# A change to a kernel

A Trainium2 kernel in Tile for eight cores. Each change is traced through the code before it is run; then its result is given, and at the end why.

## The inputs

From the reference program:

~~~python
kernel_name = 'mk_conv_seq_d2_conv_nhwc768_r2_0c302d'
~~~

The reference program's inputs, by name, type and shape, before any split over the cores:

~~~text
x: bfloat16 [4, 45, 90, 384]
L0_conv_w1: bfloat16 [2, 8, 48, 48]
L0_conv_b1: bfloat16 [2, 8, 48]
L0_conv_w2: bfloat16 [2, 8, 48, 48]
L0_conv_b2: bfloat16 [2, 8, 48]
L1_conv_w1: bfloat16 [2, 8, 48, 48]
L1_conv_b1: bfloat16 [2, 8, 48]
L1_conv_w2: bfloat16 [2, 8, 48, 48]
L1_conv_b2: bfloat16 [2, 8, 48]
~~~

## The kernel

This version passes the check below. Lines that stand in the diff are not repeated here, as marked.

~~~python
import numpy as np
import ml_dtypes
import concourse.bass as bass
from concourse import mybir
from concourse.replica_groups import (
    CoreAddress,
    get_dma_mask_from_physical,
    logical_to_physical_core_id,
)
BF = mybir.dt.bfloat16
F32 = mybir.dt.float32
ALU = mybir.AluOpType
ACT = mybir.ActivationFunctionType
B, H, W, C = 4, 45, 90, 384
CB = 48
KW = 23
KWP = 24
NH = 12
KP = 32
HS = 7
ROWS = (7, 7, 7, 7, 4, 4, 4, 5)
START = (0, 7, 14, 21, 28, 32, 36, 40)
LAM = 0.01
CORES = 8
NI = CORES * 2 * HS
def input_shard_spec():
    ax = ("core_a", "core_b", "hbm")
    spec = {}
    for layer in ("L0", "L1"):
        spec[f"{layer}_conv_w1"] = (None, ax, None, None)
        spec[f"{layer}_conv_w2"] = (None, ax, None, None)
        spec[f"{layer}_conv_b1"] = (None, ax, None)
        spec[f"{layer}_conv_b2"] = (None, ax, None)
    return spec
def _constants():
    cols = {}
    parts = []
    at = 0
    def add(name, m):
        nonlocal at
        m = np.asarray(m, np.float64)
        full = np.zeros((128, m.shape[1]))
        full[: m.shape[0]] = m
        cols[name] = (at, m.shape[0], m.shape[1])
        parts.append(full)
        at += m.shape[1]
    w = np.arange(W)[:, None]
    k = np.arange(KWP)[None, :]
    ang = 2 * np.pi * w * k / W
    live = (k < KW).astype(float)
    add("fw", np.concatenate([np.cos(ang) * live, -np.sin(ang) * live, np.zeros((W, 16))], 1) / np.sqrt(W))
    h = np.arange(H)
    kh = np.arange(H) - 22
    th = 2 * np.pi * np.outer(h, kh) / H
    c, s = np.cos(th) / np.sqrt(H), np.sin(th) / np.sqrt(H)
    bhr = np.zeros((2, H, 2, 2, H))
    bhi = np.zeros((2, H, 2, 2, H))
    for b in range(2):
        bhr[b, :, b, 0], bhr[b, :, b, 1] = c, -s
        bhi[b, :, b, 0], bhi[b, :, b, 1] = s, c
    add("bhr", bhr.reshape(2 * H, 4 * H))
    add("bhi", bhi.reshape(2 * H, 4 * H))
    early = at
    for name in ("fi",):
        m = np.zeros((2, H, 2, CORES, HS))
        for r in range(CORES):
            for i in range(HS):
                hh = START[r] + i
                if 0 <= hh < H:
                    t = 2 * np.pi * kh * hh / H
                    cc, ss = np.cos(t) / np.sqrt(H), np.sin(t) / np.sqrt(H)
                    m[0, :, 0, r, i], m[1, :, 0, r, i] = cc, -ss
                    m[0, :, 1, r, i], m[1, :, 1, r, i] = ss, cc
        add(name, m.reshape(2 * H, CORES * 2 * HS))
    kk = np.arange(KW)
    amp = np.where(kk == 0, 1.0, 2.0) / np.sqrt(W)
    t = 2 * np.pi * np.outer(kk, np.arange(W)) / W
    fin = np.zeros((2, KP, 2, 2, W))
    for j in range(2):
        fin[0, :KW, j, j] = amp[:, None] * np.cos(t)
        fin[1, :KW, j, j] = -amp[:, None] * np.sin(t)
    add("fin", fin.reshape(128, 2 * W))
    add("eye", np.eye(96))
    one = np.zeros((2, NH, 3, H))
    one[0, :, 1] = 1
    one[1, :, 2] = 1
    add("one", one.reshape(2, NH * 3 * H))
    table = np.concatenate(parts, 1).astype(np.float32).astype(ml_dtypes.bfloat16)
    return table, cols, early
# ... lines 90 to 137 stand in the diff
    x, out = ins["x"], outs[0]
    table, cols, early = _constants()
    ncol = table.shape[1]
    table_d = nc.inline_tensor(table, name="dft_tables")
    pid = nc.sync.partition_id()
    with (
        tc.sbuf_pool(name="const", bufs=1) as cp,
        tc.sbuf_pool(name="big", bufs=1) as bp,
        tc.sbuf_pool(name="work", bufs=2) as wp,
        tc.psum_pool(name="ps", bufs=1) as pp,
    ):
# ... lines 149 to 156 stand in the diff
            for n, img in enumerate(FRONT[f]):
                nc.sync.dma_start(
                    out=xs[f][:, n * H : n * H + H],
                    in_=x[img].rearrange("h w c -> w h c")[:, :, bass.ds(pid * CB, CB)],
                )
        load_x(0)
# ... lines 163 to 170 stand in the diff
            return cst[:, a : a + n]
        W10, W10N, W20, W1R, W1I, W1IN, W2R, W2I = range(8)
        o1s = [bp.tile([128, NH, 3, H], BF, name=f"o1_{i}") for i in range(2)]
        brow = cp.tile([4, 2, CB], BF, name="brow")
        for par in range(2):
            sl = slice(par * CB, (par + 1) * CB)
# ... lines 177 to 182 stand in the diff
        for par in range(2):
            sl = slice(par * CB, (par + 1) * CB)
            nc.gpsimd.dma_start(out=wst[sl, W1R : W1I + 1, sl], in_=ins["L1_conv_w1"].rearrange("r n i o -> i (r n) o"))
        for par in range(2):
            sl = slice(par * CB, (par + 1) * CB)
            nc.gpsimd.dma_start(out=wst[sl, W2R : W2I + 1, sl], in_=ins["L1_conv_w2"].rearrange("r n i o -> i (r n) o"))
        nc.gpsimd.dma_start(out=wst[96:98, W2R, 0:CB], in_=ins["L1_conv_b2"][:, 0])
        for t in o1s:
            nc.gpsimd.dma_start(
# ... lines 192 to 199 stand in the diff
        hids = [bp.tile([128, NH * H], BF, name=f"hid{i}") for i in range(2)]
        Xs = [bp.tile([128, NH, H], BF, name=f"X{i}") for i in range(2)]
        zt = [bp.tile([2 * H, 2 * KWP, CB], BF, name=f"z{i}") for i in range(2)]
        zt.append(zt[0])
        for i in range(2):
            nc.vector.memset(ss[i][:, :, KW:], 0.0)
            nc.vector.memset(t0s[i][:], 0.0)
            for t in (pqs[i], hids[i], Xs[i]):
                nc.gpsimd.memset(t[96:128], 0.0)
        Vs = [bp.tile([128, 2, CORES, HS * NH], BF, name=f"V{i}") for i in range(B)]
        Us = [bp.tile([128, 2, CORES, HS, NH], BF, name=f"U{i}") for i in range(2)]
        rbuf = [bp.tile([W, H - HS, C], BF, name=f"rc{i}") for i in range(B - 1)]
        recv = [[rbuf[i % (B - 1)][:, START[r] - HS : START[r] - HS + ROWS[r]] for r in range(1, CORES)] for i in range(B)]
        xrs = [bp.tile([W, HS, C], BF, name=f"xr{i}") for i in range(B)]
        xf = x.rearrange("b h w c -> (b h) w c")
        def least(n):
# ... lines 216 to 239 stand in the diff
                    tc.keep_in_program_order(nc.tensor.matmul(warm[:], lhsT=junk[:, 0:128], rhs=junk[:], start=True, stop=True))
            heat(11)
            def evac(e, out, in_):
                if e == "ACT":
                    nc.scalar.copy(out=out, in_=in_)
                else:
                    nc.vector.tensor_copy(out=out, in_=in_)
            def f_bpe(ps, e):
                nc.tensor.matmul(ps[0:96, 0, 0:4], lhsT=brow[:].rearrange("r a c -> r (a c)"), rhs=cc("eye")[0:4, 0:4], start=True, stop=True)
            def f_bias0(ps, e):
                nc.vector.tensor_copy(out=brow[:, 1], in_=brow[:, 0])
# ... lines 251 to 258 stand in the diff
                nc.vector.tensor_scalar(wst[0:96, W1IN], wst[0:96, W1I], -1.0, None, ALU.mult)
            fn["bias0"], fn["bpe"], fn["bias"], fn["wneg"] = f_bias0, f_bpe, f_bias, f_wneg
# ... lines 261 to 282 stand in the diff
                blk = FRONT[f].index(img)
                rows = H * len(FRONT[f])
                z = zt[f]
                pq, hid, t0, X, o1, s, U = pqs[b], hids[b], t0s[b], Xs[b], o1s[b], ss[b], Us[b]
                def add(name, g, func):
                    fn[f"{name}.{g}.{img}"] = func
                for g, (k0, k1) in enumerate(HGRP[img]):
                    def h(ps, e, k0=k0, k1=k1):
                        for i in range(k1 - k0):
                            kwh = k0 + i
                            o = ps[0:96, i // 4, 0:360].rearrange("p (q k h) -> p k q h", q=2, k=4)[:, i % 4]
                            for ri, nm in ((0, "bhr"), (1, "bhi")):
                                nc.tensor.matmul(
                                    o, lhsT=z[0:rows, ri * KWP + 2 * kwh : ri * KWP + 2 * kwh + 2, :].rearrange("p k c -> p (k c)"),
                                    rhs=cc(nm)[0:rows, blk * 90 : blk * 90 + 90].rearrange("p (q h) -> p q h", q=2),
                                    start=ri == 0, stop=ri == 1,
                                )
                    def hq(ps, e, k0=k0, k1=k1):
                        nb = (k1 - k0) // 4
                        src = ps[0:96, 0:nb, 0:360].rearrange("p a (q n) -> p a q n", q=2)
                        dst = pq[0:96, :, k0:k1].rearrange("p q (a k) h -> p a q (k h)", a=nb)
                        evac(e, dst, src)
                    add("h", g, h)
                    add("pq", g, hq)
                for g, (k0, k1) in enumerate(PARTS[img]):
                    na = 2 if k1 - k0 > 11 else 1
                    n = (k1 - k0) * H // na
                    ks = (k1 - k0) // na
                    def mm(ps, terms, k0=k0, na=na, n=n):
                        for t, (wi, src) in enumerate(terms):
                            for a in range(na):
                                c0 = k0 * H + a * n
                                nc.tensor.matmul(
                                    ps[0:96, a, 0:n], lhsT=wst[:, wi], rhs=src[:, c0 : c0 + n],
                                    start=t == 0, stop=t == len(terms) - 1,
                                )
                    def flat(t):
                        return t.rearrange("p k h -> p (k h)")
                    def l1(ps, e, mm=mm):
                        mm(ps, [(W10, flat(pq[:, 0])), (W10N, flat(pq[:, 1]))])
                    def l1e(ps, e, k0=k0, na=na, n=n):
                        nc.scalar.activation(
                            out=hid[0:96, k0 * H : k0 * H + na * n].rearrange("p (a n) -> p a n", a=na),
                            in_=ps[0:96, 0:na, 0:n], func=ACT.Relu, bias=bt[:, 0:1],
# ... lines 327 to 360 stand in the diff
                            mm(ps, [(W1R, Q), (W1I, Xf)] if q == 2 else [(W1IN, Q), (W1R, Xf)])
                        def l3e(ps, e, q=q, k0=k0, k1=k1, na=na, n=n):
                            nc.scalar.activation(
                                out=o1[0:96, k0:k1, q].rearrange("p (a k) h -> p a k h", a=na),
                                in_=ps[0:96, 0:na, 0:n].rearrange("p a (k h) -> p a k h", h=H),
                                func=ACT.Relu, bias=bt[:, 1 + q : 2 + q],
                            )
# ... lines 368 to 374 stand in the diff
                        for i in range(4):
                            kwh = 4 * g + i
                            cs = slice(i * 96, i * 96 + 96)
                            la = o1[:, kwh, 1:3].rearrange("p q h -> p (q h)")
                            lb = o1[:, kwh, 0:2].rearrange("p q h -> p (q h)")
# ... lines 380 to 405 stand in the diff
                uo = U[:].rearrange("p i r h q -> p (i r h) q")
                for g in range(2):
                    nb = 2 - g
                    def inv(ps, e, g=g, nb=nb):
                        for i in range(4 * nb):
                            nc.tensor.matmul(
                                ps[:, i // 4, (i % 4) * NI : (i % 4) * NI + NI], lhsT=sv[:, :, 8 * g + i], rhs=cc("fi")[0:90], start=True, stop=True
                            )
                    def ue(ps, e, g=g, nb=nb):
                        if img == B - 1 and g == 0:
                            nc.scalar.copy(out=rbuf[0][0:1, :, 0], in_=cst[0:1, 0 : H - HS])
                        evac(
                            e, uo[:, :, 8 * g : 8 * g + 4 * nb].rearrange("p n (a q) -> p a q n", a=nb),
                            ps[:, 0:nb, 0 : 4 * NI].rearrange("p a (q n) -> p a q n", n=NI),
                        )
                    add("inv", g, inv)
                    add("ue", g, ue)
                def send(ps, e):
                    V = Vs[img]
                    inc = 0
                    for j in range(2):
                        for i in range(2):
                            inc += col.remote_dma_broadcast_einops(
                                V[64 * i : 64 * i + 64, j], U[64 * j : 64 * j + 64, i].rearrange("p r h q -> p r (h q)"),
                                remote_sem=a2a[img], rearrange="R p S f -> S p R f",
                            )
                    col.wait_inc(a2a[img], inc, acquire=[V[:]])
                add("send", 0, send)
                V, xr = Vs[img], xrs[img]
                Vv = V[:].rearrange("p j r (h q) -> p r j h q", q=NH)
                fm = cc("fin").rearrange("p (j w) -> p j w", j=2)
                for g in range(4):
                    eye = OUT[img][g] == "ACT"
                    rw = slice(2 * g, min(2 * g + 2, HS))
                    nr = rw.stop - rw.start
                    def o(ps, e, g=g, eye=eye, nr=nr):
                        for j in range(2):
                            for a in range(nr):
                                dst = ps[0:90, a, 0:384].rearrange("p (r d j q) -> p r d j q", r=CORES, d=2, j=2)[:, :, :, j]
                                nc.tensor.matmul(dst, lhsT=fm[:, j], rhs=Vv[:, :, :, 2 * g + a], start=j == 0 or not eye, stop=not eye)
# ... lines 446 to 457 stand in the diff
                    def run(ps, e):
                        for arm in tc.SwitchCoreId([mybir.EngineType.Pool], n=128):
                            r = arm.logical % CORES
                            base = arm.logical - r
                            root = logical_to_physical_core_id(base, 0)
                            for q, lo, hi, sem in pieces:
                                if q == r:
                                    addr = CoreAddress.from_physical(root)
                                    col.remote_dma(
                                        recv[img][r - 1][:, lo:hi], xr[:, lo:hi], remote_sem=gat[img][sem],
                                        dma_engine_mask=get_dma_mask_from_physical(arm.pa.phys, root), pid=addr.pnc, routing_id=addr.rid,
                                    )
                                elif r == 0:
                                    m = get_dma_mask_from_physical(logical_to_physical_core_id(base + q, 0), root)
                                    col.wait_inc(gat[img][sem], m.bit_count(), acquire=[recv[img][q - 1][:, lo:hi]])
                        for q, lo, hi in own + tuple(p[:3] for p in pieces):
                            src = xr if q == 0 else recv[img][q - 1]
                            nc.sync.dma_start(
                                out=out[img, START[q] + lo : START[q] + hi].rearrange("h w c -> w h c"), in_=src[:, lo:hi], cond=pid == 0
                            )
                    return run
                add("ga", 0, gather(tuple((q, 0, 4, q - 1) for q in (1, 2, 3)), ((0, 0, 4),)))
                add("ga", 1, gather(tuple((q, 4, 7, q + 2) for q in (1, 2, 3)), ((0, 4, 7),)))
                add("gb", 0, gather(tuple((q, 0, ROWS[q], q + 2) for q in (4, 5, 6, 7)), ()))
            for f in range(3):
                front(f)
            for img in range(B):
                middle(img)
            banks = {}
            for line in ORDER.split():
                name, e, cls, uses = line.split(":")
# ... lines 489 to 494 stand in the diff
~~~

## The check

Each version is built for the chip and then run in the instruction-level simulator with its race detector on. The run must end, and the outputs must be finite and agree with the reference within bounds. A version can fail by a data race, a semaphore race, a deadlock, NaN or inf, wrong values, a read of memory that it has not written, or a refusal by the build. The simulator fills memory that was never written with NaN and refuses most reads of bytes that still belong to an earlier tile. Tile gives a tile its slot at its first write; tiles of one tag take their slots in the order in which the code first writes them, while other ready work may be reordered; a deadlock over slots is found when the kernel is built.

## Change 1, to the kernel above

~~~diff
--- before.py
+++ after.py
@@ -90,48 +90,49 @@
 PARTS = (((0, 4), (4, 8), (8, 12)), ((0, 4), (4, 8), (8, 12)), ((0, 12),), ((0, 12),))
 HGRP = (((0, 4), (4, 8), (8, 12)), ((0, 4), (4, 8), (8, 12)), ((0, 8), (8, 12)), ((0, 8), (8, 12)))
 FRONT = ((0,), (1,), (2, 3))
-OUT = (("DVE", "ACT", "DVE", "ACT"),) * 4
+OUT = (("DVE", "ACT", "DVE", "ACT"), ("DVE", "AP", "DVE", "AP"), ("DVE", "AP", "DVE", "AP"), ("DVE", "ACT", "DVE", "ACT"))
 ORDER = """
-bias0:DVE:0: bpe:PE:1: bias:DVE:0:bpe w.0.0:PE:2: z.0.0:ACT:0:w.0.0 w.0.1:PE:2:
-z.0.1:ACT:0:w.0.1 w.0.2:PE:2: z.0.2:ACT:0:w.0.2 wneg:DVE:0: w.1.0:PE:2: z.1.0:ACT:0:w.1.0
-h.0.0:PE:1: h.1.0:PE:2: h.2.0:PE:2: pq.0.0:DVE:0:h.0.0 l1.0.0:PE:2: pq.1.0:ACT:0:h.1.0
-l1.1.0:PE:1: l1e.0.0:ACT:0:l1.0.0 pq.2.0:DVE:0:h.2.0 l1e.1.0:ACT:0:l1.1.0 l1.2.0:PE:2: l2.0.0:PE:2:
-l1e.2.0:ACT:0:l1.2.0 l2.1.0:PE:2: l2e.0.0:DVE:0:l2.0.0 l2.2.0:PE:1: w.1.1:PE:2: z.1.1:ACT:0:w.1.1
-l2e.1.0:DVE:0:l2.1.0 l3i.0.0:PE:2: l3ie.0.0:ACT:0:l3i.0.0 l2e.2.0:DVE:0:l2.2.0 l3r.0.0:PE:2: heat:PE:1:
-l3i.1.0:PE:2: l3re.0.0:ACT:0:l3r.0.0 l3r.1.0:PE:1: neg.0.0:DVE:0: l3i.2.0:PE:2: l3ie.1.0:ACT:0:l3i.1.0
-l3r.2.0:PE:2: l3re.1.0:ACT:0:l3r.1.0 l4.0.0:PE:2: neg.1.0:DVE:0: l3ie.2.0:ACT:0:l3i.2.0 l3re.2.0:ACT:0:l3r.2.0
-l4t.0.0:ACT:0:l4.0.0 neg.2.0:DVE:0: l4e.0.0:DVE:0:l4.0.0 l4.1.0:PE:2: l4t.1.0:ACT:0:l4.1.0 l4.2.0:PE:2:
-l4t.2.0:ACT:0:l4.2.0 l4e.1.0:DVE:0:l4.1.0 w.1.2:PE:2: z.1.2:ACT:0:w.1.2 l4s.0.0:DVE:0: l4e.2.0:DVE:0:l4.2.0
-w.2.0:PE:2: z.2.0:ACT:0:w.2.0 l4s.1.0:DVE:0: l4s.2.0:DVE:0: h.0.1:PE:1: h.1.1:PE:2:
-inv.0.0:PE:2: pq.0.1:DVE:0:h.0.1 inv.1.0:PE:2: pq.1.1:ACT:0:h.1.1 h.2.1:PE:1: ue.0.0:ACT:0:inv.0.0
-ue.1.0:DVE:0:inv.1.0 send.0.0:POOL:0: l1.0.1:PE:2: heat:PE:1: l1e.0.1:ACT:0:l1.0.1 l1.1.1:PE:2:
-pq.2.1:DVE:0:h.2.1 l2.0.1:PE:2: l1e.1.1:ACT:0:l1.1.1 l1.2.1:PE:2: l2e.0.1:DVE:0:l2.0.1 l1e.2.1:ACT:0:l1.2.1
-l2.1.1:PE:1: w.2.1:PE:2: o.0.0:PE:2: l2e.1.1:DVE:0:l2.1.1 o.1.0:PE:2: oe.0.0:DVE:0:o.0.0
-o.3.0:PE:1: z.2.1:ACT:0:w.2.1 oe.1.0:ACT:0:o.1.0 o.2.0:PE:2: l3i.1.1:PE:2: oe.3.0:ACT:0:o.3.0
-oe.2.0:DVE:0:o.2.0 ga.0.0:POOL:0: l3i.0.1:PE:2: l3ie.1.1:ACT:0:l3i.1.1 ga.1.0:POOL:0: l3r.0.1:PE:1:
-l3ie.0.1:ACT:0:l3i.0.1 neg.1.1:DVE:0: l3re.0.1:ACT:0:l3r.0.1 l2.2.1:PE:2: neg.0.1:DVE:0: l3r.1.1:PE:2:
-l4.0.1:PE:2: l2e.2.1:DVE:0:l2.2.1 l3re.1.1:ACT:0:l3r.1.1 l4e.0.1:DVE:0:l4.0.1 l4.1.1:PE:2: l4t.0.1:ACT:0:l4.0.1
-l3i.2.1:PE:1: l4t.1.1:ACT:0:l4.1.1 l3r.2.1:PE:2: l4e.1.1:DVE:0:l4.1.1 l3ie.2.1:ACT:0:l3i.2.1 w.2.2:PE:2:
-l3re.2.1:ACT:0:l3r.2.1 l4s.0.1:POOL:0: neg.2.1:DVE:0: l4s.1.1:DVE:0: l4.2.1:PE:2: heat:PE:1:
-z.2.2:ACT:0:w.2.2 l4t.2.1:ACT:0:l4.2.1 l4e.2.1:DVE:0:l4.2.1 h.0.2:PE:2: l4s.2.1:DVE:0: h.1.2:PE:1:
-inv.0.1:PE:2: pq.0.2:ACT:0:h.0.2 inv.1.1:PE:2: pq.1.2:DVE:0:h.1.2 l1.0.2:PE:2: ue.0.1:ACT:0:inv.0.1
-ue.1.1:DVE:0:inv.1.1 send.0.1:POOL:0: gb.0.0:POOL:0: l1e.0.2:ACT:0:l1.0.2 h.1.3:PE:1: h.0.3:PE:2:
-pq.1.3:DVE:0:h.1.3 l2.0.2:PE:2: heat:PE:3: l2e.0.2:DVE:0:l2.0.2 o.0.1:PE:2: pq.0.3:ACT:0:h.0.3
-o.1.1:PE:2: oe.0.1:DVE:0:o.0.1 o.3.1:PE:1: oe.1.1:ACT:0:o.1.1 o.2.1:PE:2: oe.3.1:ACT:0:o.3.1
-oe.2.1:DVE:0:o.2.1 ga.0.1:POOL:0: l3i.0.2:PE:2: ga.1.1:POOL:0: l3r.0.2:PE:2: l3ie.0.2:ACT:0:l3i.0.2
-l3re.0.2:ACT:0:l3r.0.2 l1.0.3:PE:2: heat:PE:1: neg.0.2:DVE:0: l4.0.2:PE:2: l1e.0.3:ACT:0:l1.0.3
-l4.1.2:PE:2: l4t.0.2:ACT:0:l4.0.2 l4e.0.2:DVE:0:l4.0.2 l4.2.2:PE:2: l4t.1.2:ACT:0:l4.1.2 l4e.1.2:DVE:0:l4.1.2
-l4t.2.2:ACT:0:l4.2.2 l2.0.3:PE:2: heat:PE:8: l2e.0.3:DVE:0:l2.0.3 l4s.0.2:POOL:0: l4s.1.2:POOL:0:
-l4e.2.2:DVE:0:l4.2.2 l3i.0.3:PE:2: heat:PE:1: l4s.2.2:DVE:0: l3ie.0.3:ACT:0:l3i.0.3 l3r.0.3:PE:2:
-inv.0.2:PE:2: neg.0.3:DVE:0: l3re.0.3:ACT:0:l3r.0.3 inv.1.2:PE:1: ue.0.2:ACT:0:inv.0.2 ue.1.2:DVE:0:inv.1.2
-send.0.2:POOL:0: l4.0.3:PE:2: gb.0.1:POOL:0: l4.1.3:PE:2: l4e.0.3:DVE:0:l4.0.3 l4t.0.3:ACT:0:l4.0.3
-l4.2.3:PE:2: heat:PE:3: l4t.1.3:ACT:0:l4.1.3 l4e.1.3:DVE:0:l4.1.3 l4t.2.3:ACT:0:l4.2.3 o.0.2:PE:2:
-l4s.0.3:POOL:0: l4e.2.3:DVE:0:l4.2.3 o.1.2:PE:2: oe.0.2:DVE:0:o.0.2 l4s.1.3:POOL:0: o.2.2:PE:2:
-oe.1.2:ACT:0:o.1.2 o.3.2:PE:1: oe.2.2:DVE:0:o.2.2 l4s.2.3:POOL:0: oe.3.2:ACT:0:o.3.2 ga.0.2:POOL:0:
-inv.0.3:PE:2: ga.1.2:POOL:0: inv.1.3:PE:2: heat:PE:9: ue.0.3:ACT:0:inv.0.3 ue.1.3:DVE:0:inv.1.3
-send.0.3:POOL:0: gb.0.2:POOL:0: o.0.3:PE:2: o.1.3:PE:2: oe.0.3:DVE:0:o.0.3 o.2.3:PE:2:
-oe.2.3:DVE:0:o.2.3 oe.1.3:ACT:0:o.1.3 o.3.3:PE:1: oe.3.3:ACT:0:o.3.3 ga.0.3:POOL:0: ga.1.3:POOL:0:
-gb.0.3:POOL:0:
+bias0:DVE:: bpe:PE:6: bias:DVE::bpe x.0.1:POOL:: x.0.0:DVE:: x.0.2:DVE::
+w.0.0:PE:0-1: w.0.1:PE:2-3: z.0.0:ACT::w.0.0 x.1.0:POOL:: x.1.1:DVE:: w.0.2:PE:4-5:
+z.0.1:ACT::w.0.1 w.1.1:PE:0-1: x.1.2:POOL:: wneg:DVE:: z.0.2:DVE::w.0.2 w.1.0:PE:2-3:
+z.1.1:ACT::w.1.1 h.0.0:PE:6: z.1.0:DVE::w.1.0 h.1.0:PE:4: pq.0.0:ACT::h.0.0 h.2.0:PE:5:
+pq.1.0:ACT::h.1.0 l1.0.0:PE:0: pq.2.0:DVE::h.2.0 l1e.0.0:ACT::l1.0.0 l1.1.0:PE:1: x.2.1:POOL::
+x.2.2:DVE:: l1e.1.0:ACT::l1.1.0 l1.2.0:PE:2: l2.0.0:PE:3: l1e.2.0:ACT::l1.2.0 l2.1.0:PE:6:
+w.1.2:PE:4-5: l2e.0.0:ACT::l2.0.0 l2e.1.0:ACT::l2.1.0 l2s.0.0:DVE:: l2.2.0:PE:0: x.2.0:POOL::
+w.2.2:PE:2-3: l2e.2.0:ACT::l2.2.0 l2s.1.0:DVE:: l3i.0.0:PE:1: l3r.0.0:PE:6: l2s.2.0:DVE::
+l3ie.0.0:ACT::l3i.0.0 l3i.1.0:PE:0: l3re.0.0:ACT::l3r.0.0 l3r.1.0:PE:1: neg.0.0:DVE:: l3ie.1.0:ACT::l3i.1.0
+l3i.2.0:PE:6: l3re.1.0:ACT::l3r.1.0 l3r.2.0:PE:0: heat:PE:2: neg.1.0:DVE:: l3ie.2.0:ACT::l3i.2.0
+l3re.2.0:ACT::l3r.2.0 neg.2.0:DVE:: z.1.2:ACT::w.1.2 z.2.2:DVE::w.2.2 l4.0.0:PE:0-1: l4.1.0:PE:4-5:
+l4e.0.0:ACT::l4.0.0 l4.2.0:PE:2-3: l4e.1.0:ACT::l4.1.0 l4s.0.0:DVE:: h.0.1:PE:6: l4e.2.0:ACT::l4.2.0
+h.1.1:PE:0: l4s.1.0:DVE:: h.2.1:PE:1: pq.0.1:ACT::h.0.1 w.2.1:PE:4-5: l4s.2.0:DVE::
+pq.1.1:ACT::h.1.1 l1.0.1:PE:2: l1.1.1:PE:3: pq.2.1:DVE::h.2.1 l1e.0.1:ACT::l1.0.1 inv.1.0:PE:6:
+l1e.1.1:ACT::l1.1.1 z.2.1:DVE::w.2.1 ue.1.0:ACT::inv.1.0 inv.0.0:PE:0-1: l2.0.1:PE:2: l2.1.1:PE:3:
+l1.2.1:PE:6: ue.0.0:DVE::inv.0.0 w.2.0:PE:4-5: l1e.2.1:ACT::l1.2.1 l2e.0.1:ACT::l2.0.1 l2.2.1:PE:6:
+heat:PE:3: l2e.1.1:ACT::l2.1.1 l2s.0.1:DVE:: send.0.0:POOL:: l2e.2.1:ACT::l2.2.1 z.2.0:ACT::w.2.0
+l2s.1.1:DVE:: l3i.0.1:PE:2: l3r.0.1:PE:0: l3ie.0.1:ACT::l3i.0.1 l3i.1.1:PE:1: l3re.0.1:ACT::l3r.0.1
+l3r.1.1:PE:3: neg.0.1:DVE:: h.0.2:PE:4-5: l3ie.1.1:ACT::l3i.1.1 l3re.1.1:ACT::l3r.1.1 neg.1.1:DVE::
+l2s.2.1:DVE:: l4.0.1:PE:0-1: pq.0.2:ACT::h.0.2 l4.1.1:PE:2-3: l4e.0.1:DVE::l4.0.1 l3i.2.1:PE:6:
+l3r.2.1:PE:4: o.3.0:PE:5: l3ie.2.1:ACT::l3i.2.1 l3re.2.1:ACT::l3r.2.1 l4s.0.1:POOL:: o.0.0:PE:0-1:
+neg.2.1:DVE:: oe.3.0:ACT::o.3.0 h.1.2:PE:6: oe.0.0:DVE::o.0.0 l4e.1.1:ACT::l4.1.1 l4.2.1:PE:4-5:
+pq.1.2:ACT::h.1.2 l4s.1.1:DVE:: o.1.0:PE:2-3: l4e.2.1:ACT::l4.2.1 o.2.0:PE:0-1: oe.1.0:ACT::o.1.0
+l1.0.2:PE:4-5: oe.2.0:DVE::o.2.0 h.1.3:PE:6: l1e.0.2:ACT::l1.0.2 ga.0.0:POOL:: h.0.3:PE:2-3:
+l4s.2.1:DVE:: ga.1.0:POOL:: pq.1.3:ACT::h.1.3 l2.0.2:PE:0-1: pq.0.3:DVE::h.0.3 inv.0.1:PE:4-5:
+l2e.0.2:ACT::l2.0.2 inv.1.1:PE:6: ue.0.1:ACT::inv.0.1 l1.0.3:PE:2-3: heat:PE:2: l2s.0.2:DVE::
+l1e.0.3:ACT::l1.0.3 ue.1.1:DVE::inv.1.1 l3i.0.2:PE:0-1: l3r.0.2:PE:4-5: send.0.1:POOL:: l3ie.0.2:ACT::l3i.0.2
+gb.0.0:POOL:: l2.0.3:PE:2-3: heat:PE:2: l3re.0.2:ACT::l3r.0.2 neg.0.2:DVE:: l2e.0.3:ACT::l2.0.3
+l4.0.2:PE:0-1: l2s.0.3:DVE:: o.1.1:PE:4-5: o.0.1:PE:2-3: oe.1.1:ACT::o.1.1 o.3.1:PE:6:
+heat:PE:1: oe.0.1:DVE::o.0.1 oe.3.1:ACT::o.3.1 o.2.1:PE:4-5: oa.1.1:POOL:: l4e.0.2:ACT::l4.0.2
+oa.3.1:DVE:: l4.1.2:PE:2-3: oe.2.1:DVE::o.2.1 l4.2.2:PE:0-1: l4e.1.2:ACT::l4.1.2 l4s.0.2:DVE::
+ga.0.1:POOL:: l3i.0.3:PE:4-5: ga.1.1:POOL:: l4e.2.2:ACT::l4.2.2 l3r.0.3:PE:2-3: heat:PE:3:
+l4s.1.2:DVE:: l3ie.0.3:ACT::l3i.0.3 l4s.2.2:DVE:: l3re.0.3:ACT::l3r.0.3 neg.0.3:DVE:: inv.0.2:PE:0-1:
+inv.1.2:PE:6: ue.0.2:ACT::inv.0.2 l4.0.3:PE:4-5: ue.1.2:DVE::inv.1.2 l4.1.3:PE:2-3: l4e.0.3:DVE::l4.0.3
+send.0.2:POOL:: l4.2.3:PE:0-1: heat:PE:4: gb.0.1:POOL:: l4e.1.3:ACT::l4.1.3 l4s.0.3:DVE::
+l4e.2.3:ACT::l4.2.3 l4s.1.3:DVE:: l4s.2.3:POOL:: o.0.2:PE:4-5: o.2.2:PE:2-3: oe.0.2:DVE::o.0.2
+o.3.2:PE:6: o.1.2:PE:0-1: heat:PE:4: oe.2.2:DVE::o.2.2 oe.1.2:ACT::o.1.2 oe.3.2:ACT::o.3.2
+oa.1.2:DVE:: inv.0.3:PE:4-5: oa.3.2:DVE:: ga.0.2:POOL:: inv.1.3:PE:0: heat:PE:9:
+ue.0.3:ACT::inv.0.3 ga.1.2:POOL:: ue.1.3:DVE::inv.1.3 send.0.3:POOL:: gb.0.2:POOL:: o.0.3:PE:2-3:
+o.1.3:PE:0-1: oe.0.3:DVE::o.0.3 o.3.3:PE:6: oe.1.3:ACT::o.1.3 o.2.3:PE:4-5: oe.3.3:ACT::o.3.3
+oe.2.3:DVE::o.2.3 ga.0.3:POOL:: gb.0.3:POOL:: ga.1.3:POOL::
 """
 def kernel(tc, ins, outs):
     nc = tc.nc
@@ -149,8 +150,8 @@
         main = cols["one"][0]
         cst = cp.tile([128, main], BF, name="cst")
         nc.scalar.dma_start(out=cst[:, 0:early], in_=table_d[:, 0:early])
-        xs = [bp.tile([W, 128, CB], BF, name=f"xs{f}") for f in range(2)]
-        xs.append(xs[0])
+        xs = [bp.tile([W, H * len(FRONT[f]), CB], BF, name=f"xs{f}") for f in range(3)]
+        xp = [bp.tile([W, CB, H * len(FRONT[f])], BF, name=f"xp{f}") for f in range(3)]
         wst = cp.tile([128, 8, 96], BF, name="wst")
         junk = cp.tile([128, 512], BF, name="junk")
         def load_x(f):
@@ -163,8 +164,6 @@
         nc.vector.memset(junk[:], 0.0)
         nc.gpsimd.memset(wst[:], 0.0)
         nc.scalar.activation(out=junk[0:1, 0:1], in_=junk[0:1, 0:1], func=ACT.Relu)
-        nc.vector.memset(xs[0][:, H:128], 0.0)
-        nc.vector.memset(xs[1][:, H:128], 0.0)
         nc.scalar.dma_start(out=cst[:, early:], in_=table_d[:, early:main])
         def cc(name):
             a, _, n = cols[name]
@@ -177,6 +176,7 @@
             nc.scalar.dma_start(out=wst[sl, W10, sl], in_=ins["L0_conv_w1"][0, 0])
             nc.scalar.dma_start(out=wst[sl, W20, sl], in_=ins["L0_conv_w2"][0, 0])
         load_x(1)
+        load_x(2)
         nc.gpsimd.dma_start(out=brow[0:1, 0], in_=ins["L0_conv_b1"][0, 0:1])
         nc.gpsimd.dma_start(out=brow[1:2, 0], in_=ins["L0_conv_b2"][0, 0:1])
         nc.gpsimd.dma_start(out=brow[2:4, 0], in_=ins["L1_conv_b1"][:, 0])
@@ -192,8 +192,6 @@
                 out=t[96:128].rearrange("r k q h -> r (k q h)"), in_=table_d[0:32, main : main + NH * 3 * H]
             )
         bt = cp.tile([96, 4], F32, name="bt")
-        bhi = cp.tile([96, 1], F32, name="bhi")
-        blo = cp.tile([96, 1], F32, name="blo")
         ss = [bp.tile([2 * H, 2, KP, 24], BF, name=f"s{i}") for i in range(2)]
         t0s = [bp.tile([128, NH, 2 * H], BF, name=f"t0_{i}") for i in range(2)]
         pqs = [bp.tile([128, 2, NH, H], BF, name=f"pq{i}") for i in range(2)]
@@ -216,24 +214,26 @@
             return (pid + 8 - n) // 8
         row = pid * 4 + (least(1) + least(2) + least(3) + least(4)) * 3
         last = (least(1) + least(2) + least(3) + least(4)) * 7 + (least(5) + least(6)) * 4 + least(7) * 2
-        def load_rows():
-            for i in range(B):
-                n = HS if i < B - 1 else 5
-                nc.sync.dma_start(out=xrs[i][:, 0:n], in_=xf[bass.ds(row + i * H, n)].rearrange("h w c -> w h c"))
-            nc.sync.dma_start(
-                out=xrs[B - 1][:, 5:HS],
-                in_=xf[bass.ds(last + ((B - 1) * H + 5), 2)].rearrange("h w c -> w h c"),
-            )
+        for i in range(B):
+            n = HS if i < B - 1 else 5
+            nc.sync.dma_start(out=xrs[i][:, 0:n], in_=xf[bass.ds(row + i * H, n)].rearrange("h w c -> w h c"))
+        nc.sync.dma_start(
+            out=xrs[B - 1][:, 5:HS],
+            in_=xf[bass.ds(last + ((B - 1) * H + 5), 2)].rearrange("h w c -> w h c"),
+        )
         shared = [v[:] for v in Vs] + [t[:] for t in rbuf]
         with tc.collective(replica_groups=[list(range(CORES))], shared_outs=shared, sems=B + B * 10) as col:
             a2a = col.sems[:B]
             gat = [col.sems[B + 10 * i : B + 10 * i + 10] for i in range(B)]
-            tts, evs = {}, {}
+            uvs, vts, ots = {}, {}, {}
             fn = {}
-            def bank(cls, name):
-                if cls == 2:
-                    return pp.tile([128, 2, 512], F32, name=name, tag="p2", bufs=3)
-                return pp.tile([128, 1, 512], F32, name=name, tag="p1", bufs=1)
+            pairs = [pp.tile([128, 2, 512], F32, name=f"bank{i}") for i in range(3)]
+            single = pp.tile([128, 1, 512], F32, name="bank6")
+            def bank(which):
+                b = [int(c) for c in which.split("-")]
+                if b[0] == 6:
+                    return single
+                return pairs[b[0] // 2][:, b[0] % 2 : b[0] % 2 + len(b)]
             warm = pp.tile([128, 512], F32, name="warm", tag="warm", bufs=1)
             def heat(n):
                 for _ in range(n):
@@ -251,8 +251,7 @@
             def f_bias(ps, e):
                 nc.vector.tensor_copy(out=bt[:], in_=ps[0:96, 0, 0:4])
                 nc.vector.tensor_scalar(wst[0:96, W10N], wst[0:96, W10], -1.0, None, ALU.mult)
-                nc.vector.tensor_scalar(bhi[:], bt[:, 1:2], 0.5, 0.5 * LAM, ALU.mult, ALU.add)
-                nc.vector.tensor_scalar(blo[:], bt[:, 1:2], 0.5, -0.5 * LAM, ALU.mult, ALU.add)
+                nc.vector.tensor_scalar(bt[:, 1:2], bt[:, 1:2], 0.5, None, ALU.mult)
                 nc.vector.tensor_scalar(wst[0:96, W20], wst[0:96, W20], 0.5, None, ALU.mult)
             def f_wneg(ps, e):
                 nc.vector.tensor_copy(out=wst[96:98, W2R, CB : 2 * CB], in_=wst[96:98, W2R, 0:CB])
@@ -261,22 +260,21 @@
             def front(f):
                 rows = H * len(FRONT[f])
                 for g in range(3):
+                    def perm(ps, e, g=g):
+                        eng = nc.gpsimd if e == "POOL" else nc.vector
+                        cs = slice(16 * g, 16 * g + 16)
+                        eng.tensor_copy(out=xp[f][:, cs], in_=xs[f][:, :, cs].rearrange("w h c -> w c h"))
                     def w(ps, e, g=g):
-                        if f == 2 and g == 0:
-                            pass
                         for i in range(16):
                             nc.tensor.matmul(
-                                ps[:, i // 8, (i % 8) * 64 : (i % 8) * 64 + 64],
-                                lhsT=xs[f][:, :, 16 * g + i], rhs=cc("fw")[0:W], start=True, stop=True,
+                                ps[0:rows, i // 8, (i % 8) * 64 : (i % 8) * 64 + 64],
+                                lhsT=xp[f][:, 16 * g + i], rhs=cc("fw")[0:W], start=True, stop=True,
                             )
-                        if f == 0 and g == 2:
-                            load_x(2)
-                            load_rows()
                     def z(ps, e, g=g):
                         src = ps[0:rows].rearrange("p a (c k) -> p a c k", k=64)[:, :, :, 0:48]
                         dst = zt[f][0:rows, :, 16 * g : 16 * g + 16].rearrange("p k (a c) -> p a c k", a=2)
                         evac(e, dst, src)
-                    fn[f"w.{f}.{g}"], fn[f"z.{f}.{g}"] = w, z
+                    fn[f"x.{f}.{g}"], fn[f"w.{f}.{g}"], fn[f"z.{f}.{g}"] = perm, w, z
             def middle(img):
                 b = img % 2
                 f = next(q for q in range(3) if img in FRONT[q])
@@ -327,34 +325,44 @@
                         )
                     def l2(ps, e, mm=mm):
                         mm(ps, [(W20, hid[:])])
-                    def l2e(ps, e, k0=k0, k1=k1, na=na, n=n, ks=ks):
+                    def l2e(ps, e, k0=k0, na=na, n=n, g=g):
+                        uv = wp.tile([96, 540], BF, name="uv", tag="uv")
+                        uvs[img, g] = uv
+                        nc.scalar.activation(
+                            out=uv[:, 0 : na * n].rearrange("p (a n) -> p a n", a=na),
+                            in_=ps[0:96, 0:na, 0:n], func=ACT.Identity, bias=bt[:, 1:2],
+                        )
+                    def l2s(ps, e, k0=k0, k1=k1, g=g):
+                        uv = uvs[img, g]
+                        n = (k1 - k0) * H
                         tm = wp.tile([96, 540], BF, name="tm", tag="tm")
                         sy = wp.tile([CB, H], BF, name="sy", tag="sy")
-                        def t0_part(a):
-                            nc.vector.scalar_tensor_tensor(
-                                t0[0:96, k0 + ks * a : k0 + ks * (a + 1), 0:H], ps[0:96, a, 0:n].rearrange("p (k h) -> p k h", h=H), blo[:],
-                                tm[:, n * a : n * a + n].rearrange("p (k h) -> p k h", h=H), ALU.add, ALU.max,
+                        nc.vector.tensor_scalar(tm[:, 0:n], uv[:, 0:n], -0.5 * LAM, 0.5 * LAM, ALU.max, ALU.min)
+                        def kv(t, a, b):
+                            return t[:, a * H : b * H].rearrange("p (k h) -> p k h", h=H)
+                        m = 4 if k0 == 0 and k1 > 4 else 0
+                        a = k0
+                        for b in (k0 + m, k1):
+                            if b == a:
+                                continue
+                            nc.vector.tensor_tensor(
+                                t0[0:96, a:b, 0:H], kv(uv, a - k0, b - k0), kv(tm, a - k0, b - k0), ALU.subtract
                             )
-                        def x_part(a):
-                            kk = slice(k0 + ks * a, k0 + ks * (a + 1))
-                            nc.vector.tensor_tensor(X[0:96, kk], pq[0:96, 0, kk], t0[0:96, kk, 0:H], ALU.add)
-                        nc.vector.tensor_scalar(
-                            tm[:, 0 : na * n].rearrange("p (a n) -> p a n", a=na), ps[0:96, 0:na, 0:n], bhi[:], 0.0, ALU.add, ALU.min
-                        )
-                        t0_part(0)
-                        if k0 == 0:
-                            nc.vector.tensor_tensor(sy[:], t0[0:CB, 0, 0:H], t0[0:CB, 0, 0:H][:, ::-1], ALU.add)
-                        if na == 2:
-                            t0_part(1)
+                            if a == 0:
+                                nc.vector.tensor_tensor(sy[:], t0[0:CB, 0, 0:H], t0[0:CB, 0, 0:H][:, ::-1], ALU.add)
+                            a = b
                         if k0 == 0:
                             nc.vector.tensor_copy(out=t0[0:CB, 0, 0:H], in_=sy[:])
-                        if na == 2:
-                            x_part(1)
-                        x_part(0)
+                        if m:
+                            nc.vector.tensor_tensor(X[0:96, m:k1], pq[0:96, 0, m:k1], t0[0:96, m:k1, 0:H], ALU.add)
+                            nc.vector.tensor_tensor(X[0:96, 0:m], pq[0:96, 0, 0:m], t0[0:96, 0:m, 0:H], ALU.add)
+                        else:
+                            nc.vector.tensor_tensor(X[0:96, k0:k1], pq[0:96, 0, k0:k1], t0[0:96, k0:k1, 0:H], ALU.add)
                     add("l1", g, l1)
                     add("l1e", g, l1e)
                     add("l2", g, l2)
                     add("l2e", g, l2e)
+                    add("l2s", g, l2s)
                     for q in (2, 1):
                         def l3(ps, e, q=q, mm=mm):
                             Q, Xf = flat(pq[:, 1]), flat(X[:])
@@ -368,7 +376,8 @@
                         add(f"l3{'ri'[q - 1]}", g, l3)
                         add(f"l3{'ri'[q - 1]}e", g, l3e)
                     def neg(ps, e, k0=k0, k1=k1):
-                        nc.vector.tensor_scalar(o1[0:96, k0:k1, 0], o1[0:96, k0:k1, 2], -1.0, None, ALU.mult)
+                        eng = nc.gpsimd if e == "POOL" else nc.vector
+                        eng.tensor_scalar(o1[0:96, k0:k1, 0], o1[0:96, k0:k1, 2], -1.0, None, ALU.mult)
                     add("neg", g, neg)
                 for g in range(3):
                     def l4(ps, e, g=g):
@@ -380,26 +389,23 @@
                             nc.tensor.matmul(ps[0:90, 1, cs], lhsT=t0[:, kwh], rhs=cc("eye"), start=True, stop=True)
                             nc.tensor.matmul(ps[0:90, 0, cs], lhsT=la, rhs=wst[:, W2R], start=True, stop=False)
                             nc.tensor.matmul(ps[0:90, 0, cs], lhsT=lb, rhs=wst[:, W2I], start=False, stop=True)
-                    def l4t(ps, e, g=g):
-                        tt = wp.tile([2 * H, 384], BF, name="tt", tag="tt", bufs=4)
-                        tts[img, g] = tt
-                        evac(e, tt[:], ps[0:90, 1, 0:384])
                     def l4e(ps, e, g=g):
-                        cl = wp.tile([2 * H, 384], BF, name="cl", tag="cl")
-                        ev = wp.tile([2 * H, 384], BF, name="ev", tag="ev", bufs=4)
-                        evs[img, g] = ev
-                        nc.vector.tensor_scalar(cl[:], ps[0:90, 0, 0:384], -LAM, LAM, ALU.max, ALU.min)
-                        nc.vector.tensor_tensor(ev[:], ps[0:90, 0, 0:384], cl[:], ALU.subtract)
+                        vt = wp.tile([2 * H, 2, 384], BF, name="vt", tag="vt", bufs=4)
+                        vts[img, g] = vt
+                        evac(e, vt[:], ps[0:90, :, 0:384])
                     def l4s(ps, e, g=g):
+                        vt = vts[img, g]
                         nk = 8 if g < 2 else 7
                         eng = nc.gpsimd if e == "POOL" else nc.vector
+                        cl = wp.tile([2 * H, 384], BF, name="cl", tag="cl" + e)
+                        eng.tensor_scalar(cl[:], vt[:, 0], -LAM, LAM, ALU.max, ALU.min)
+                        eng.tensor_tensor(cl[:], vt[:, 0], cl[:], ALU.subtract)
                         eng.tensor_tensor(
                             s[:, :, 8 * g : 8 * g + nk, :].rearrange("p j k q -> p k j q"),
-                            evs[img, g][:].rearrange("p (k j q) -> p k j q", j=2, q=24)[:, 0:nk],
-                            tts[img, g][:].rearrange("p (k j q) -> p k j q", j=2, q=24)[:, 0:nk], ALU.add,
+                            cl[:].rearrange("p (k j q) -> p k j q", j=2, q=24)[:, 0:nk],
+                            vt[:, 1].rearrange("p (k j q) -> p k j q", j=2, q=24)[:, 0:nk], ALU.add,
                         )
                     add("l4", g, l4)
-                    add("l4t", g, l4t)
                     add("l4e", g, l4e)
                     add("l4s", g, l4s)
                 sv = s[:].rearrange("p j k (l q) -> p (j k l) q", l=2)
@@ -446,12 +452,20 @@
                         if eye:
                             for a in range(nr):
                                 nc.tensor.matmul(ps[0:90, a, 0:384], lhsT=cc("eye")[0:90, 0:90], rhs=xr[:, 2 * g + a], start=False, stop=True)
-                    def oe(ps, e, eye=eye, rw=rw, nr=nr):
-                        if eye:
+                    def oe(ps, e, g=g, rw=rw, nr=nr):
+                        if OUT[img][g] == "ACT":
                             evac(e, xr[:, rw], ps[0:90, 0:nr, 0:384])
+                        elif OUT[img][g] == "DVE":
+                            nc.vector.tensor_tensor(xr[:, rw], ps[0:90, 0:nr, 0:384], xr[:, rw], ALU.add)
                         else:
-                            eng = nc.gpsimd if e == "POOL" else nc.vector
-                            eng.tensor_tensor(xr[:, rw], ps[0:90, 0:nr, 0:384], xr[:, rw], ALU.add)
+                            ot = wp.tile([W, 2, C], BF, name="ot", tag="ot")
+                            ots[img, g] = ot
+                            evac(e, ot[:, 0:nr], ps[0:90, 0:nr, 0:384])
+                    def oa(ps, e, g=g, rw=rw, nr=nr):
+                        eng = nc.gpsimd if e == "POOL" else nc.vector
+                        eng.tensor_tensor(xr[:, rw], ots[img, g][:, 0:nr], xr[:, rw], ALU.add)
+                    if OUT[img][g] == "AP":
+                        add("oa", g, oa)
                     add("o", g, o)
                     add("oe", g, oe)
                 def gather(pieces, own):
@@ -489,6 +503,6 @@
                 if name == "heat":
                     heat(int(cls))
                     continue
-                if cls != "0":
-                    banks[name] = bank(int(cls), "ps_" + name.replace(".", "_"))
-                fn[name](banks.get(name if cls != "0" else uses), e)
+                if cls:
+                    banks[name] = bank(cls)
+                fn[name](banks.get(name if cls else uses), e)
~~~

### Trace

1. The diff, in order:
   - OUT gains "AP" for images 1 and 2, g 1 and 3. ORDER names fixed PSUM banks and adds `x`, `l2s`, `oa`; `l4t` goes.
   - xs becomes three tiles and three xp tiles are new. The padding memsets go, and load_x(2) and the row loads move early.
   - bhi and blo go. PSUM tags p1 and p2 become `pairs` and `single`.
   - `w` reads xp and writes 45 or 90 partitions.
   - l2e becomes an ACT evacuation into tag uv plus l2s. l4t and l4e become one vt, and l4s does the threshold in tags clDVE and clPOOL.
   - oe/oa use a new tag ot.

2. Parsing. `"bias0:DVE::"` splits to four fields with cls `''`, so `fn[name](banks.get(uses), e)` runs. `w.0.0:PE:0-1:` gives `pairs[0][:, 0:2]`, `l1.1.0:PE:1:` gives `pairs[0][:, 1:2]`, and 6 gives `single`. PSUM holds 3×2 + 1 + warm = 8 banks, which is exact.

3. Is any bank rewritten before its reader is issued?
   - First: l1.0.0 takes 0 and l1e.0.0 reads it; l2.2.0 takes 0 later.
   - Middle: w.1.2 holds 4-5 until z.1.2, and l4.1.0 takes 4-5 afterwards. w.2.2 holds 2-3 until z.2.2, then l4.2.0 takes 2-3. o.3.0 takes 5 beside l3r.2.1 in 4, and l4.2.1 takes 4-5 after oe.3.0 and l3re.2.1.
   - Last: inv.0.3 takes 4-5 after oe.0.2, and o.2.3 takes 4-5 after ue.0.3.
   - Two-bank users (among them w, l4, inv.0, h.0.3, l1.0.2) all receive two. Tile orders same-bank accesses, so this closes.

4. Front data. xs[1] is `[90, 45, 48]`, and load_x fills columns n*45 to n*45+45; for f=2 that is 0:45 and 45:90, the whole tile. perm g=0,1,2 writes xp channels 0:16, 16:32, 32:48, and `w` g reads exactly channels 16g to 16g+15. Each x.f.g precedes its w.f.g, for example x.1.1 before w.1.1. The matmul has K=90 and M=45 or 90, and `z` reads `ps[0:rows]`, so no unwritten partition is read. Pool handles SBUF only here.

5. Aliases. zt[2] is zt[0]; z.2.2 follows h.2.0, and h.0.2 follows z.2.0. pqs[0] is rewritten by pq.0.2 after l3r.2.0; t0s[1] by l2s.0.3 after l4.2.1; ss[1] by l4s.0.3 after inv.1.1. All three l4s precede each image's inv.

6. l2s arithmetic. W20 and bt column 1 are halved, so uv is half the preactivation and the clip is ±0.005. For (0,12), m=4: the loop does 0:4, takes sy from k=0, then does 4:12. For (0,4), m=0: b=0 is skipped and 0:4 runs. For (4,8), b=4 is skipped. X takes 4:12 then 0:4. The old `min(v+hi,0)`, `max(v+lo,·)` form is the same soft threshold. Values hold.

7. Slots. uv has 2 buffers: l2e.0.0, l2e.1.0, then l2s.0.0 before l2e.2.0. vt has 4, with at most three waiting per image. ot has 2: oe.1.1 and oe.3.1, both consumed before oe.1.2. No slot cycle appears.

8. Outputs and collectives. For "AP", `eye` is false, so each matmul starts and stops alone; oe copies to ot and oa adds into xr. oa.1.1, oa.3.1 and oe.2.1 precede ga.0.1. For image 3, the ACT copy into `rbuf[0][0:1, :, 0]` in ue.0.3 comes after the traced output DMAs of ga.0.0, ga.1.0 and gb.0.0, and send.0.3 follows. The late swap of gb.0.3 and ga.1.3 uses separate semaphores.

9. SBUF growth: does it fit? Bytes per partition:
   - const: the cst width is 64+180+180+112+180+96 = 812 columns, 1624 bytes; wst 1536, junk 1024, brow 192, bt 16. Sum 4392.
   - big: o1 6480, ss 6144, t0 4320, pq 4320, hid 2160, X 2160, z 9216, V 10752, U 5376, rbuf 3×29184 = 87552, xr 21504. Sum 159984.
   - xs: 4320+4320+8640 = 17280; xp the same. Together 34560, against 24576 before.
   - work: uv 2160, tm 2160, sy 180, vt 6144, cl two tags 3072, ot 3072. Sum 16788, against 10020 before.

   Total: 4392+159984+34560+16788 = 215724.

10. The limit. The Trainium skill's SBUF page gives 224 KiB active per partition less 16 KiB of descriptor scratch, about 208 KiB or 212992 bytes. The kernel issues Pool-queue DMAs, which need that scratch. The new total exceeds the figure by 2732 bytes before padding. The earlier version's total is 4392+8 + 159984 + 24576 + 10020 = 198980, which fits. Do lifetimes help? Every big tile has its own name in a `bufs=1` pool, all four pools are open together, and no printed line shares xs with xp. The page's figure is approximate, so a builder reserving less scratch would admit the kernel.

11. Weighing. Order, banks, slots, values and the image-3 gate all close. The riskiest new access there is `w` reading xp, closed by the x steps ahead of it. The one thing left open against the change is space: 215724 bytes against about 212992, met at build time before anything runs. The forecast is a refusal for lack of SBUF, with doubt over the exact reserve.

Verdict before the run: the build refuses it (chance of passing: 42 in 100).

### Result

The version was refused by the build.

~~~text
ValueError: Not enough space for pool "work" with 16.4375 kb per partition, max_allocated=0 in MemoryType.SB. There was 13.40625 kb per partition left
Pool allocated at kernel.py:164
~~~

## Trying a fix

Steps 9 and 10 found this: pool "work" wants 16.4375 kb, the 16788 bytes padded to 16832, and only 13.40625 kb is left, so 3104 bytes are missing. Sharing xp0's bytes with xp2 frees 4320; xs0 cannot be shared with xs2 in the same way, because load_x(2) precedes x.0.*.

~~~diff
--- before.py
+++ after.py
@@ -152,5 +152,6 @@
         nc.scalar.dma_start(out=cst[:, 0:early], in_=table_d[:, 0:early])
         xs = [bp.tile([W, H * len(FRONT[f]), CB], BF, name=f"xs{f}") for f in range(3)]
-        xp = [bp.tile([W, CB, H * len(FRONT[f])], BF, name=f"xp{f}") for f in range(3)]
+        xp = [bp.tile([W, CB, H * len(FRONT[f])], BF, name=f"xp{f}") for f in (1, 2)]
+        xp.insert(0, xp[1][:, :, 0:H])
         wst = cp.tile([128, 8, 96], BF, name="wst")
         junk = cp.tile([128, 512], BF, name="junk")
~~~

The space left grows to 17.625 kb against 16.4375 kb, 1216 bytes to spare. The new risk is the shared storage: x.2.1, x.2.2 and x.2.0 all follow w.0.0, w.0.1 and w.0.2 in ORDER, so Tile makes each overwrite wait for the earlier reads, and no cycle arises. Channel groups stay disjoint and columns contiguous. The build stopped before simulation, so a hidden later fault is the main doubt. Chance of passing: 83 in 100.

The patched version passed the check.

The run confirms that the shortage is gone and that the check finds no other fault; the patched version was not run on a chip. The patch cures the fault: `xp[0]` becomes a view of `xp[2]`'s first `H` columns, so one staging tile of 4320 bytes goes. It gives up the chance for the `x.2` steps to write while the `w.0` matmuls still read. The work pool and the three `xs` tiles keep their sizes.

## Why change 1 failed

Pools that are open together add up, and in a `bufs=1` pool each separately named tile that is given no shared tag or `offset=` keeps bytes of its own, whether or not its data is dead. The sum must stay within the usable bytes per partition that the Trainium skill's SBUF page gives, about 208 KiB. Before the change there were two `xs` tiles, with `xs[2]` an alias of `xs[0]`, and no `xp`, and the work pool took 10020 bytes, so the total of 198980 stayed well below that. The change adds 9984 bytes of `xs` and `xp` and 6768 of work tiles; either growth alone would have fitted, and together they do not.

With const and big rounded up to 32 bytes per tile, they take 4416 and 194688 bytes, 199104 together. The room that the message leaves brings this to 212832, which is 160 bytes under the page's 212992; no printed line accounts for those 160.

On a chip. The build refuses this version, so no program exists and nothing reaches a chip.

The trace in hindsight. Steps 9 and 10 decided it, and both hold. The unpadded 4392 + 159984 + 34560 + 16788 = 215724 recounts correctly, as do the excess of 2732 and the earlier 198980. With 32-byte padding the total becomes 215936. Step 10's doubt that a smaller scratch reserve might admit the kernel is settled: the room implied is 212832 bytes. Its question about lifetimes pointed to the repair, since `xp[0]` is dead before `xp[2]` is first written. The refused build did not test the bank, slot and value findings of steps 3 to 8; the patched version, which changes only the storage of `xp[0]`, passed.

To carry over. When a change adds staging tiles to an SBUF layout already near its limit, add every open pool in bytes per partition, each tag's largest tile rounded up to 32 bytes and multiplied by its `bufs`, and compare with about 208 KiB.
